# A change to a kernel

A Trainium2 kernel in Tile for eight cores. Each change is traced through the code before it is run; then its result is given, and at the end why.

## The inputs

From the reference program:

~~~python
kernel_name = 'mk_adj_resnorm_d2_adj_r2_4374d4'
_drawn_inputs = setup_float32
def setup_float32(seed: int=0):
    np.random.seed(seed)
    _w = jnp.asarray
    def _rec_inputs():
        import jax
        import jax.numpy as jnp
        _gk = jax.random.key(0)
        x = 7.22e-05 + 1 * jax.random.normal(jax.random.fold_in(_gk, 1), (1354, 512), jnp.float32)
        _a = jax.random.bernoulli(jax.random.fold_in(_gk, 2), 0.0118168, (1354, 1354))
        _a = jnp.logical_or(_a, jnp.eye(1354, dtype=bool))
        _af = _a.astype(jnp.float32)
        _af = _af * jax.random.uniform(jax.random.fold_in(_gk, 3), (1354, 1354), jnp.float32, 0.05, 1)
        adj = _af
        return (x, adj)
    x, adj = _rec_inputs()
    def _L0_gnn_setup():
        import jax, jax.numpy as jnp
        import numpy as np
        N = 4096
        IN_FEATURES = 512
        OUT_FEATURES = 512
        key = jax.random.key(0)
        k_x, k_adj, k_w, k_b = jax.random.split(key, 4)
        x = jax.random.normal(k_x, (N, IN_FEATURES), dtype=jnp.float32)
        adj = jax.random.uniform(k_adj, (N, N), dtype=jnp.float32)
        stdv = 1.0 / np.sqrt(OUT_FEATURES)
        weight = jax.random.uniform(k_w, (IN_FEATURES, OUT_FEATURES), dtype=jnp.float32, minval=-stdv, maxval=stdv)
        bias = jax.random.uniform(k_b, (OUT_FEATURES,), dtype=jnp.float32, minval=-stdv, maxval=stdv)
        return {'x': x, 'adj': adj, 'weight': weight, 'bias': bias}
    _L0_gnn_all = _L0_gnn_setup()
    _L0_gnn_in = {k: v for k, v in _L0_gnn_all.items() if k in ('weight', 'bias')}
    del _L0_gnn_all
    def _L1_gnn_setup():
        import jax, jax.numpy as jnp
        import numpy as np
        N = 4096
        D = 512
        def adjacent_mat(adj):
            adj = adj + jnp.eye(adj.shape[0], dtype=adj.dtype)
            deg = jnp.sum(adj, axis=1)
            dinv = jnp.where(deg > 0, deg ** (-0.5), 0.0).astype(adj.dtype)
            return dinv[:, None] * adj * dinv[None, :]
        key = jax.random.key(0)
        k1, k2 = jax.random.split(key)
        x = jax.random.normal(k1, (N, D), dtype=jnp.float32)
        Coefficient2 = 1e-08 * jnp.ones((N, N), dtype=jnp.float32)
        A = jax.random.uniform(k2, (N, N), dtype=jnp.float32)
        return {'x': x, 'Coefficient2': Coefficient2, 'A': A}
    _L1_gnn_all = _L1_gnn_setup()
    _L1_gnn_in = {k: v for k, v in _L1_gnn_all.items() if k in ()}
    del _L1_gnn_all
    return {'x': x, 'adj': adj, 'L0_gnn_weight': _L0_gnn_in['weight'], 'L0_gnn_bias': _L0_gnn_in['bias']}
def setup_float32(seed=0):
    import zlib
    import numpy as np
    out = dict(_drawn_inputs(seed))
    spreads = {}
    factors = {}
    for name, (base, spread) in spreads.items():
        noise = np.random.default_rng([zlib.crc32(name.encode()), seed]).standard_normal(out[name].shape)
        drawn = base * np.exp(spread * noise) if base else spread * noise
        out[name] = jnp.asarray(drawn.astype(out[name].dtype))
    for name, factor in factors.items():
        out[name] = (out[name] * factor).astype(out[name].dtype)
    return out
def setup_inputs():
    return {k: jnp.asarray(v).astype(jnp.bfloat16) for k, v in setup_float32(0).items()}
~~~

## The kernel

This version passes the check below.

~~~python
import numpy as np
from concourse import mybir
import concourse.bass as bass
from concourse.masks import make_identity
ACT = mybir.ActivationFunctionType
ALU = mybir.AluOpType
AX = mybir.AxisListType
N = 1354
D = 512
H = 256
L = 171
ST = 169
MT = [(0, 128), (128, 43)]
KN = [128] * 10 + [88]
CH = [slice(0, H), slice(H, D)]
def input_shard_spec():
    return {}
def kernel(tc, ins, outs):
    nc = tc.nc
    bf = mybir.dt.bfloat16
    f32 = mybir.dt.float32
    A, x, W, b = ins["adj"], ins["x"], ins["L0_gnn_weight"], ins["L0_gnn_bias"]
    out = outs[0]
    G = [list(range(8))]
    mask_np = np.ones((88, 1), np.float32)
    for R in range(7):
        mask_np[R * 11 + 9] = 0
        mask_np[R * 11 + 10] = 0
    mask_d = nc.inline_tensor(mask_np)
    tmask_np = np.ones((8, 43), np.float32)
    tmask_np[:7, 41:] = 0
    tmask_d = nc.inline_tensor(tmask_np)
    def dram(h, off, dims):
        return bass.AP(tensor=h[:, :].tensor, offset=off, ap=[list(d) for d in dims])
    def sub(t, off, dims):
        a = t[:]
        return bass.AP(tensor=a.tensor, offset=a.offset + off, ap=[list(a.ap[0])] + [list(d) for d in dims])
    with (
        tc.sbuf_pool(name="sb", bufs=1) as sb,
        tc.psum_pool(name="ps", bufs=1) as ps,
    ):
        def pt_bank(shape, dt):
            return ps.tile(shape, dt, name="pt", bufs=3)
        def pu_bank():
            return ps.tile([128, 512], f32, name="pu", bufs=5)
        def pair(nm, dt, w=D):
            return [sb.tile([m, w], dt, name=f"{nm}{i}") for i, (_, m) in enumerate(MT)]
        arow = pair("arow", bf, N)
        xrow = pair("xrow", bf)
        xm = [sb.tile([128, 2, D], bf, name=f"xm{j}") for j in range(4)]
        xt = sb.tile([128, 2, D], bf, name="xt")
        xz = sb.tile([88, D], bf, name="xz")
        acol = sb.tile([128, 10, L], bf, name="acol")
        acolz = sb.tile([88, L], bf, name="acolz")
        ws = [sb.tile([128, 2, D], bf, name=f"ws{j}") for j in range(2)]
        bs = sb.tile([1, D], bf, name="bs")
        mask = sb.tile([88, 1], f32, name="mask")
        tmk = sb.tile([43, 1], f32, name="tmk")
        tmb = sb.tile([43, 1], bf, name="tmb")
        ones = sb.tile([128, 128], bf, name="ones")
        epst = sb.tile([128, 1], f32, name="epst")
        warm = sb.tile([128, 1], f32, name="warm")
        ident = sb.tile([128, 128], bf, name="ident")
        arp = [sb.tile([m, 3, 128], bf, name=f"arp{i}") for i, (_, m) in enumerate(MT)]
        art = sb.tile([128, 10, L], bf, name="art")
        artz = sb.tile([88, L], bf, name="artz")
        asum = sb.tile([128, 10, L], bf, name="asum")
        asumz = sb.tile([88, L], bf, name="asumz")
        ut = sb.tile([128, 4, L], bf, name="ut")
        rsum = sb.tile([128, 2], f32, name="rsum")
        cpart = sb.tile([128, 32], f32, name="cpart")
        junk = sb.tile([43, N], bf, name="junk")
        cpm = sb.tile([128, 8, 2], f32, name="cpm")
        cpt = sb.tile([43, 8, 2], f32, name="cpt")
        dd = sb.tile([128, 2], f32, name="dd")
        dg = sb.tile([128, 2], f32, name="dg")
        dinv = sb.tile([128, 2], f32, name="dinv")
        dhalf = sb.tile([128, 2], f32, name="dhalf")
        x1 = pair("x1", f32)
        zd = pair("zd", f32)
        zr = pair("zr", bf)
        tr = pair("tr", bf)
        orow = pair("or", bf)
        zm = [sb.tile([128, 8, H], bf, name=f"zm{h}") for h in range(2)]
        zt = [sb.tile([128, 2, H], bf, name=f"zt{h}") for h in range(2)]
        zz = [sb.tile([88, H], bf, name=f"zz{h}") for h in range(2)]
        tm = [sb.tile([128, 8, H], bf, name=f"tm{h}") for h in range(2)]
        tt = [sb.tile([128, 2, H], bf, name=f"tt{h}") for h in range(2)]
        tz = [sb.tile([88, H], bf, name=f"tz{h}") for h in range(2)]
        o0 = sb.tile([128, 8, D], bf, name="o0")
        o1 = sb.tile([43, 8, D], bf, name="o1")
        Z = (zm, zt, zz)
        T = (tm, tt, tz)
        shared = [t[:] for t in zm + zt + zz + tm + tt + tz + [o0, o1, cpm, cpt]]
        with (
            tc.collective(replica_groups=G, shared_outs=shared, sems=7) as cc,
            tc.manual_schedule(),
        ):
            xv = x[:1352, :].rearrange("(r l) f -> l r f", r=8)
            nc.sync.dma_start(out=xm[0][:], in_=xv[0:128, 0:2, :])
            pid = nc.sync.partition_id()
            for i, (o, m) in enumerate(MT):
                nc.sync.dma_start(out=arow[i][:], in_=A[bass.ds(pid * ST + o, m), :])
            nc.sync.dma_start(out=tmk[:], in_=tmask_d[bass.ds(pid, 1), :].rearrange("a l -> l a"))
            for j in range(1, 4):
                nc.sync.dma_start(out=xm[j][:], in_=xv[0:128, 2 * j:2 * j + 2, :])
            for k in range(2):
                nc.sync.dma_start(out=xt[:, k, :], in_=dram(x, (128 + 16 * k) * D, [[ST * D, 8], [D, 16], [1, D]]))
            nc.sync.dma_start(out=xz[:], in_=dram(x, 160 * D, [[ST * D, 8], [D, 11], [1, D]]))
            for i, (o, m) in enumerate(MT):
                nc.sync.dma_start(out=xrow[i][:], in_=x[bass.ds(pid * ST + o, m), :])
            for j in range(2):
                nc.sync.dma_start(out=ws[j][:], in_=W[256 * j:256 * j + 256, :].rearrange("(k p) f -> p k f", p=128))
            nc.scalar.dma_start(out=bs[:], in_=b[:].unsqueeze(0))
            nc.scalar.dma_start(out=mask[:], in_=mask_d[:, :])
            nc.vector.memset(ones[:], 1.0)
            nc.vector.memset(epst[:], 1e-5)
            nc.vector.memset(rsum[:], 0.0)
            nc.vector.memset(dd[:], 0.0)
            nc.scalar.activation(warm[:], epst[:], ACT.Sqrt)
            make_identity(nc, ident[:])
            def spin(n, w=None):
                r = ones[:] if w is None else w
                pw = pt_bank([128, 512], f32)
                for _ in range(n):
                    nc.tensor.matmul(pw[:, :r.shape[-1]], lhsT=ones[:], rhs=r, start=True, stop=True)
            spin(40)
            def arT_in(i, q):
                return arow[i][:, ST * q:ST * q + 128] if q < 8 else arp[i][:, q - 8, :KN[q]]
            def perm(i):
                nc.vector.tensor_copy(arp[i][:, 0:2, :].rearrange("p q (r s) -> p q r s", r=8), sub(arow[i], 128, [[16, 2], [ST, 8], [1, 16]]))
                nc.vector.tensor_copy(arp[i][:, 2, 0:88].rearrange("p (r s) -> p r s", r=8), sub(arow[i], 160, [[ST, 8], [1, 11]]))
            perm(0)
            nc.vector.tensor_copy(tmb[:], tmk[:])
            perm(1)
            for gs in ((0, 1, 2), (3, 4, 5)):
                pts = [pt_bank([128, 2, 256], f32) for _ in gs]
                for i, (o, m) in enumerate(MT):
                    for g, pt in zip(gs, pts):
                        for k, q in enumerate((2 * g, 2 * g + 1)):
                            if q < 11:
                                nc.tensor.matmul(pt[:KN[q], k, o:o + m], lhsT=arT_in(i, q), rhs=ident[:m, :m], start=True, stop=True)
                for g, pt in zip(gs, pts):
                    if g == 5:
                        nc.vector.tensor_scalar(artz[:], pt[:88, 0, :L], mask[:], None, op0=ALU.mult)
                    elif g % 2 == 0:
                        nc.scalar.copy(art[:, 2 * g:2 * g + 2, :], pt[:, :, :L])
                    else:
                        nc.vector.tensor_copy(art[:, 2 * g:2 * g + 2, :], pt[:, :, :L])
            pc = pu_bank()
            for i, (o, m) in enumerate(MT):
                for i2, (o2, m2) in enumerate(MT):
                    for S in range(8):
                        cc_ = 16 * i2 + 2 * S + i
                        nc.tensor.matmul(pc[:m2, cc_:cc_ + 1], lhsT=arow[i][:, ST * S + o2:ST * S + o2 + m2],
                                         rhs=(ones[:, 0:1] if i == 0 else tmb[:]), start=True, stop=True)
            nc.scalar.copy(cpart[:, 0:16], pc[:, 0:16])
            nc.scalar.copy(cpart[:43, 16:32], pc[:43, 16:32])
            nc.vector.tensor_reduce(rsum[:, 0:1], arow[0][:], axis=AX.X, op=ALU.add)
            nc.scalar.activation(junk[:], arow[1][:], ACT.Copy, accum_out=rsum[:43, 1:2])
            cc.remote_dma_broadcast_einops(cpm[:], cpart[:, 0:16].rearrange("p (r f) -> p r f", f=2), remote_sem=cc.sems[6], rearrange="R p S f -> S p R f")
            cc.remote_dma_broadcast_einops(cpt[:], cpart[:43, 16:32].rearrange("p (r f) -> p r f", f=2), remote_sem=cc.sems[6], rearrange="R p S f -> S p R f")
            nc.gpsimd.memset(acol[0:1, 0, 0:1], 0.0)
            nc.gpsimd.memset(acol[0:1, 8, 0:1], 0.0)
            av = A[:1352, :].rearrange("(r l) f -> l r f", r=8)
            nc.sync.dma_start(out=acol[:, 0:8, :], in_=av[0:128, :, bass.ds(pid * ST, L)])
            for k in range(2):
                nc.sync.dma_start(out=acol[:, 8 + k, :], in_=A[:1352, :].rearrange("(r l) f -> r l f", r=8)[:, 128 + 16 * k:144 + 16 * k, bass.ds(pid * ST, L)])
            nc.sync.dma_start(out=acolz[:], in_=bass.AP(tensor=A[:, :].tensor, offset=A[160:161, bass.ds(pid * ST, L)].offset, ap=[[ST * N, 8], [N, 11], [1, L]]))
            def AT(q):
                return art[:, q, :] if q < 10 else artz[:]
            def AS(q):
                return asum[:, q, :] if q < 10 else asumz[:]
            def xk(q, ft):
                c = slice(ft * 128, ft * 128 + 128)
                if q < 8:
                    return xm[q // 2][:, q % 2, c]
                return xt[:, q - 8, c] if q < 10 else xz[:, c]
            pu = [pu_bank() for _ in range(4)]
            for q in range(8):
                for ft in range(4):
                    nc.tensor.matmul(pu[ft][:, :L], lhsT=xk(q, ft), rhs=AT(q), start=(q == 0), stop=False)
            for ft in range(4):
                for q in range(8, 11):
                    nc.tensor.matmul(pu[ft][:, :L], lhsT=xk(q, ft), rhs=AT(q), start=False, stop=(q == 10))
                if ft % 2:
                    nc.scalar.copy(ut[:, ft, :], pu[ft][:, :L])
                else:
                    nc.vector.tensor_copy(ut[:, ft, :], pu[ft][:, :L])
            cc.wait_inc(cc.sems[6], 32, acquire=[cpm[:], cpt[:]])
            nc.vector.tensor_reduce(dd[:, 0:1], cpm[:], axis=AX.XY, op=ALU.add)
            nc.vector.tensor_reduce(dd[:43, 1:2], cpt[:], axis=AX.XY, op=ALU.add)
            nc.vector.tensor_tensor(dd[:], dd[:], rsum[:], op=ALU.add)
            nc.vector.tensor_scalar(dd[:], dd[:], 0.5, 1.0, op0=ALU.mult, op1=ALU.add)
            nc.vector.tensor_scalar(dg[:], dd[:], 0.0, None, op0=ALU.is_gt)
            nc.vector.tensor_scalar(dd[:], dd[:], 1e-30, None, op0=ALU.max)
            nc.scalar.activation(dd[:], dd[:], ACT.Sqrt)
            nc.vector.reciprocal(dd[:], dd[:])
            nc.vector.tensor_tensor(dinv[:], dd[:], dg[:], op=ALU.mult)
            nc.vector.tensor_scalar(dhalf[:], dinv[:], 0.5, None, op0=ALU.mult)
            grp = []
            for k in range(2):
                grp.append((pu_bank()[:, 0:H], 0, 128, CH[k]))
            grp.append((pu_bank()[:43, :], 128, 43, slice(0, D)))
            for p, o, m, c in grp:
                nc.tensor.matmul(p, lhsT=ident[:m, :m], rhs=xrow[0 if o == 0 else 1][:, c], start=True, stop=False)
                nc.tensor.matmul(p, lhsT=ones[:1, :m], rhs=bs[:, c], start=False, stop=False)
            for p, o, m, c in grp:
                for ft in range(4):
                    nc.tensor.matmul(p, lhsT=ut[:, ft, o:o + m], rhs=ws[ft // 2][:, ft % 2, c], start=False, stop=(ft == 3))
            hh = [[grp[0][0], grp[1][0]], [grp[2][0][:, c] for c in CH]]
            def ln_small(st, i, m, nm):
                mv = sb.tile([m, 2], f32, name=f"mv{nm}{i}")
                rs = sb.tile([m, 1], f32, name=f"rs{nm}{i}")
                nb = sb.tile([m, 1], f32, name=f"nb{nm}{i}")
                nc.vector.bn_aggr(mv[:], st[:])
                nc.scalar.activation(rs[:], mv[:, 1:2], ACT.Sqrt, bias=epst[:m])
                nc.vector.reciprocal(rs[:], rs[:])
                nc.vector.scalar_tensor_tensor(nb[:], mv[:, 0:1], -1.0, rs[:], op0=ALU.mult, op1=ALU.mult)
                return rs, nb
            lns = []
            for i, (o, m) in enumerate(MT):
                st = sb.tile([m, 2, 6], f32, name=f"sta{i}")
                for k in range(2):
                    nc.vector.bn_stats(st[:, k, :], hh[i][k])
                rs, nb = ln_small(st, i, m, "a")
                lns.append((rs, nb))
                rd = sb.tile([m, 1], f32, name=f"rd{i}")
                nd = sb.tile([m, 1], f32, name=f"nd{i}")
                nc.vector.tensor_tensor(rd[:], rs[:], dinv[:m, i:i + 1], op=ALU.mult)
                nc.vector.tensor_tensor(nd[:], nb[:], dinv[:m, i:i + 1], op=ALU.mult)
                nc.vector.tensor_scalar(zr[i][:, 0:H], hh[i][0], rd[:], nd[:], op0=ALU.mult, op1=ALU.add)
                nc.scalar.activation(zr[i][:, H:D], hh[i][1], ACT.Identity, bias=nd[:], scale=rd[:])
            def send(src, fam, h, sem):
                fm, ft_, fz = fam
                c = CH[h]
                cc.remote_dma_broadcast_einops(fm[h][:], src[0][:, c], remote_sem=sem, repeat="R p f -> S p R f")
                cc.remote_dma_broadcast_einops(ft_[h][:], src[1][0:32, c], remote_sem=sem, repeat="R (q s) f -> S (R s) q f", sizes={"s": 16})
                cc.remote_dma_broadcast_einops(fz[h][:], src[1][32:43, c], remote_sem=sem, repeat="R s f -> S (R s) f")
            def recv(fam, h, sem):
                cc.wait_inc(sem, 48, acquire=[t[h][:] for t in fam])
            def kt(fam, h, q):
                fm, ft_, fz = fam
                return fm[h][:, q, :] if q < 8 else (ft_[h][:, q - 8, :] if q < 10 else fz[h][:])
            for h in range(2):
                send(zr, Z, h, cc.sems[h])
            for h in range(2):
                recv(Z, h, cc.sems[h])
            nc.vector.tensor_tensor(asum[:], art[:], acol[:], op=ALU.add)
            nc.vector.scalar_tensor_tensor(asumz[:], acolz[:], mask[:], artz[:], op0=ALU.mult, op1=ALU.add)
            for i, (o, m) in enumerate(MT):
                nc.scalar.activation(zd[i][:], zr[i][:], ACT.Copy, scale=dinv[:m, i:i + 1])
            for i, (o, m) in enumerate(MT):
                rs, nb = lns[i]
                for k, c in enumerate(CH):
                    nc.scalar.activation(x1[i][:, c], hh[i][k], ACT.Identity, bias=nb[:], scale=rs[:])
            spin(9, xm[0][:, 0, :])
            def mains(p, mat, fam, h):
                for q in range(11):
                    nc.tensor.matmul(p, lhsT=mat(q)[:, 0:128], rhs=kt(fam, h, q), start=(q == 0), stop=(q == 10))
            def tails(mat, fam, h, nm):
                pa = pu_bank()
                sa = sb.tile([128, 2, 43], bf, name=f"sa{nm}{h}")
                pb = pt_bank([43, H], f32)
                for g in range(2):
                    for q in range(11):
                        nc.tensor.matmul(pa[:, g * 64:g * 64 + 43], lhsT=kt(fam, h, q)[:, g * 128:g * 128 + 128], rhs=mat(q)[:, 128:L], start=(q == 0), stop=(q == 10))
                nc.scalar.copy(sa[:], pa[:, 0:128].rearrange("p (g c) -> p g c", g=2)[:, :, 0:43])
                for g in range(2):
                    nc.tensor.matmul(pb[:, g * 128:g * 128 + 128], lhsT=sa[:, g, :], rhs=ident[:], start=True, stop=True)
                return pb
            for h in range(2):
                c = CH[h]
                p2 = pu_bank()
                mains(p2[:, :H], AS, Z, h)
                nc.vector.scalar_tensor_tensor(tr[0][:, c], p2[:, :H], dhalf[:, 0:1], zd[0][:, c], op0=ALU.mult, op1=ALU.add)
                pb = tails(AS, Z, h, "t")
                nc.vector.scalar_tensor_tensor(tr[1][:, c], pb[:], dhalf[:43, 1:2], zd[1][:, c], op0=ALU.mult, op1=ALU.add)
            for h in range(2):
                send(tr, T, h, cc.sems[2 + h])
            for h in range(2):
                recv(T, h, cc.sems[2 + h])
            spin(4, xm[0][:, 0, :])
            py = [pu_bank(), pu_bank()]
            stb = [sb.tile([m, 2, 6], f32, name=f"stb{i}") for i, (_, m) in enumerate(MT)]
            def fin(i, p, h):
                nc.vector.tensor_tensor(x1[i][:, CH[h]], p, x1[i][:, CH[h]], op=ALU.add)
                nc.vector.bn_stats(stb[i][:, h, :], x1[i][:, CH[h]])
            def norm(i, m):
                rs, nb = ln_small(stb[i], i, m, "b")
                nc.scalar.activation(orow[i][:, 0:H], x1[i][:, 0:H], ACT.Identity, bias=nb[:], scale=rs[:])
                nc.vector.tensor_scalar(orow[i][:, H:D], x1[i][:, H:D], rs[:], nb[:], op0=ALU.mult, op1=ALU.add)
            mains(py[0][:, :H], AT, T, 0)
            fin(0, py[0][:, :H], 0)
            pb0 = tails(AT, T, 0, "y")
            mains(py[1][:, :H], AT, T, 1)
            fin(0, py[1][:, :H], 1)
            norm(0, 128)
            fin(1, pb0[:], 0)
            pb1 = tails(AT, T, 1, "y")
            fin(1, pb1[:], 1)
            norm(1, 43)
            cc.remote_dma_broadcast_einops(o0[:], orow[0][:], remote_sem=cc.sems[4], repeat="R p f -> S p R f")
            cc.remote_dma_broadcast_einops(o1[:], orow[1][:], remote_sem=cc.sems[5], repeat="R p f -> S p R f")
            cc.wait_inc(cc.sems[4], 16, acquire=[o0[:]])
            cc.wait_inc(cc.sems[5], 16, acquire=[o1[:]])
        ov = out[:1352, :].rearrange("(r l) f -> l r f", r=8)
        nc.sync.dma_start(out=ov[0:128], in_=o0[:])
        nc.scalar.dma_start(out=ov[128:169], in_=o1[:41])
        nc.sync.dma_start(out=out[1352:1354, :], in_=o1[41:43, 7, :])
~~~

## The check

Each version is built for the chip and then run in the instruction-level simulator with its race detector on. The run must end, and the outputs must be finite and agree with the reference within bounds. A version can fail by a data race, a semaphore race, a deadlock, NaN or inf, wrong values, a read of memory that it has not written, or a refusal by the build. The simulator fills memory that was never written with NaN and refuses most reads of bytes that still belong to an earlier tile. Tile gives a tile its slot at its first write; tiles of one tag take their slots in the order in which the code first writes them, while other ready work may be reordered; a deadlock over slots is found when the kernel is built.

## Change 1, to the kernel above

~~~diff
--- before.py
+++ after.py
@@ -2,6 +2,7 @@
 from concourse import mybir
 import concourse.bass as bass
 from concourse.masks import make_identity
+from concourse.libnrt import PhysicalAddress, get_dma_mask_from_physical, logical_to_physical_core_id
 ACT = mybir.ActivationFunctionType
 ALU = mybir.AluOpType
 AX = mybir.AxisListType
@@ -67,11 +68,12 @@
         asum = sb.tile([128, 10, L], bf, name="asum")
         asumz = sb.tile([88, L], bf, name="asumz")
         ut = sb.tile([128, 4, L], bf, name="ut")
-        rsum = sb.tile([128, 2], f32, name="rsum")
+        one_f = sb.tile([128, 1], f32, name="one_f")
         cpart = sb.tile([128, 32], f32, name="cpart")
         junk = sb.tile([43, N], bf, name="junk")
-        cpm = sb.tile([128, 8, 2], f32, name="cpm")
-        cpt = sb.tile([43, 8, 2], f32, name="cpt")
+        rsum = sb.tile([128, 2], f32, name="rsum")
+        cpx = sb.tile([128, 8, 2], f32, name="cpx")
+        cpy = sb.tile([43, 8, 2], f32, name="cpy")
         dd = sb.tile([128, 2], f32, name="dd")
         dg = sb.tile([128, 2], f32, name="dg")
         dinv = sb.tile([128, 2], f32, name="dinv")
@@ -91,7 +93,7 @@
         o1 = sb.tile([43, 8, D], bf, name="o1")
         Z = (zm, zt, zz)
         T = (tm, tt, tz)
-        shared = [t[:] for t in zm + zt + zz + tm + tt + tz + [o0, o1, cpm, cpt]]
+        shared = [t[:] for t in zm + zt + zz + tm + tt + tz + [o0, o1, cpx, cpy]]
         with (
             tc.collective(replica_groups=G, shared_outs=shared, sems=7) as cc,
             tc.manual_schedule(),
@@ -115,6 +117,7 @@
             nc.scalar.dma_start(out=mask[:], in_=mask_d[:, :])
             nc.vector.memset(ones[:], 1.0)
             nc.vector.memset(epst[:], 1e-5)
+            nc.vector.memset(one_f[:], 1.0)
             nc.vector.memset(rsum[:], 0.0)
             nc.vector.memset(dd[:], 0.0)
             nc.scalar.activation(warm[:], epst[:], ACT.Sqrt)
@@ -125,6 +128,10 @@
                 for _ in range(n):
                     nc.tensor.matmul(pw[:, :r.shape[-1]], lhsT=ones[:], rhs=r, start=True, stop=True)
             spin(40)
+            def spin2():
+                pw = pu_bank()
+                for _ in range(9):
+                    nc.tensor.matmul(pw[:, 0:128], lhsT=ones[:], rhs=ones[:], start=True, stop=True)
             def arT_in(i, q):
                 return arow[i][:, ST * q:ST * q + 128] if q < 8 else arp[i][:, q - 8, :KN[q]]
             def perm(i):
@@ -140,6 +147,7 @@
                         for k, q in enumerate((2 * g, 2 * g + 1)):
                             if q < 11:
                                 nc.tensor.matmul(pt[:KN[q], k, o:o + m], lhsT=arT_in(i, q), rhs=ident[:m, :m], start=True, stop=True)
+                spin2()
                 for g, pt in zip(gs, pts):
                     if g == 5:
                         nc.vector.tensor_scalar(artz[:], pt[:88, 0, :L], mask[:], None, op0=ALU.mult)
@@ -147,6 +155,21 @@
                         nc.scalar.copy(art[:, 2 * g:2 * g + 2, :], pt[:, :, :L])
                     else:
                         nc.vector.tensor_copy(art[:, 2 * g:2 * g + 2, :], pt[:, :, :L])
+            def AT(q):
+                return art[:, q, :] if q < 10 else artz[:]
+            def AS(q):
+                return asum[:, q, :] if q < 10 else asumz[:]
+            def xk(q, ft):
+                c = slice(ft * 128, ft * 128 + 128)
+                if q < 8:
+                    return xm[q // 2][:, q % 2, c]
+                return xt[:, q - 8, c] if q < 10 else xz[:, c]
+            def u_part(q):
+                for ft in range(4):
+                    nc.tensor.matmul(pu[ft][:, :L], lhsT=xk(q, ft), rhs=AT(q), start=(q == 0), stop=False)
+            pu = [pu_bank() for _ in range(4)]
+            for q in range(4):
+                u_part(q)
             pc = pu_bank()
             for i, (o, m) in enumerate(MT):
                 for i2, (o2, m2) in enumerate(MT):
@@ -158,8 +181,8 @@
             nc.scalar.copy(cpart[:43, 16:32], pc[:43, 16:32])
             nc.vector.tensor_reduce(rsum[:, 0:1], arow[0][:], axis=AX.X, op=ALU.add)
             nc.scalar.activation(junk[:], arow[1][:], ACT.Copy, accum_out=rsum[:43, 1:2])
-            cc.remote_dma_broadcast_einops(cpm[:], cpart[:, 0:16].rearrange("p (r f) -> p r f", f=2), remote_sem=cc.sems[6], rearrange="R p S f -> S p R f")
-            cc.remote_dma_broadcast_einops(cpt[:], cpart[:43, 16:32].rearrange("p (r f) -> p r f", f=2), remote_sem=cc.sems[6], rearrange="R p S f -> S p R f")
+            cc.remote_dma_broadcast_einops(cpx[:], cpart[:, 0:16].rearrange("p (r f) -> p r f", f=2), remote_sem=cc.sems[6], rearrange="R p S f -> S p R f")
+            cc.remote_dma_broadcast_einops(cpy[:], cpart[:43, 16:32].rearrange("p (r f) -> p r f", f=2), remote_sem=cc.sems[6], rearrange="R p S f -> S p R f")
             nc.gpsimd.memset(acol[0:1, 0, 0:1], 0.0)
             nc.gpsimd.memset(acol[0:1, 8, 0:1], 0.0)
             av = A[:1352, :].rearrange("(r l) f -> l r f", r=8)
@@ -167,19 +190,8 @@
             for k in range(2):
                 nc.sync.dma_start(out=acol[:, 8 + k, :], in_=A[:1352, :].rearrange("(r l) f -> r l f", r=8)[:, 128 + 16 * k:144 + 16 * k, bass.ds(pid * ST, L)])
             nc.sync.dma_start(out=acolz[:], in_=bass.AP(tensor=A[:, :].tensor, offset=A[160:161, bass.ds(pid * ST, L)].offset, ap=[[ST * N, 8], [N, 11], [1, L]]))
-            def AT(q):
-                return art[:, q, :] if q < 10 else artz[:]
-            def AS(q):
-                return asum[:, q, :] if q < 10 else asumz[:]
-            def xk(q, ft):
-                c = slice(ft * 128, ft * 128 + 128)
-                if q < 8:
-                    return xm[q // 2][:, q % 2, c]
-                return xt[:, q - 8, c] if q < 10 else xz[:, c]
-            pu = [pu_bank() for _ in range(4)]
-            for q in range(8):
-                for ft in range(4):
-                    nc.tensor.matmul(pu[ft][:, :L], lhsT=xk(q, ft), rhs=AT(q), start=(q == 0), stop=False)
+            for q in range(4, 8):
+                u_part(q)
             for ft in range(4):
                 for q in range(8, 11):
                     nc.tensor.matmul(pu[ft][:, :L], lhsT=xk(q, ft), rhs=AT(q), start=False, stop=(q == 10))
@@ -187,28 +199,52 @@
                     nc.scalar.copy(ut[:, ft, :], pu[ft][:, :L])
                 else:
                     nc.vector.tensor_copy(ut[:, ft, :], pu[ft][:, :L])
-            cc.wait_inc(cc.sems[6], 32, acquire=[cpm[:], cpt[:]])
-            nc.vector.tensor_reduce(dd[:, 0:1], cpm[:], axis=AX.XY, op=ALU.add)
-            nc.vector.tensor_reduce(dd[:43, 1:2], cpt[:], axis=AX.XY, op=ALU.add)
-            nc.vector.tensor_tensor(dd[:], dd[:], rsum[:], op=ALU.add)
-            nc.vector.tensor_scalar(dd[:], dd[:], 0.5, 1.0, op0=ALU.mult, op1=ALU.add)
-            nc.vector.tensor_scalar(dg[:], dd[:], 0.0, None, op0=ALU.is_gt)
-            nc.vector.tensor_scalar(dd[:], dd[:], 1e-30, None, op0=ALU.max)
-            nc.scalar.activation(dd[:], dd[:], ACT.Sqrt)
-            nc.vector.reciprocal(dd[:], dd[:])
-            nc.vector.tensor_tensor(dinv[:], dd[:], dg[:], op=ALU.mult)
-            nc.vector.tensor_scalar(dhalf[:], dinv[:], 0.5, None, op0=ALU.mult)
+            hh = [[], []]
             grp = []
-            for k in range(2):
-                grp.append((pu_bank()[:, 0:H], 0, 128, CH[k]))
-            grp.append((pu_bank()[:43, :], 128, 43, slice(0, D)))
-            for p, o, m, c in grp:
-                nc.tensor.matmul(p, lhsT=ident[:m, :m], rhs=xrow[0 if o == 0 else 1][:, c], start=True, stop=False)
+            for i, (o, m) in enumerate(MT):
+                for k in range(2):
+                    p = pu_bank()[:m, 0:H]
+                    hh[i].append(p)
+                    grp.append((p, i, o, m, CH[k]))
+            for p, i, o, m, c in grp:
+                nc.tensor.matmul(p, lhsT=ident[:m, :m], rhs=xrow[i][:, c], start=True, stop=False)
                 nc.tensor.matmul(p, lhsT=ones[:1, :m], rhs=bs[:, c], start=False, stop=False)
-            for p, o, m, c in grp:
+            for p, i, o, m, c in grp:
                 for ft in range(4):
                     nc.tensor.matmul(p, lhsT=ut[:, ft, o:o + m], rhs=ws[ft // 2][:, ft % 2, c], start=False, stop=(ft == 3))
-            hh = [[grp[0][0], grp[1][0]], [grp[2][0][:, c] for c in CH]]
+            cc.wait_inc(cc.sems[6], 32, acquire=[cpx[:], cpy[:]])
+            nc.vector.tensor_reduce(dd[:, 0:1], cpx[:], axis=AX.XY, op=ALU.add)
+            nc.vector.tensor_reduce(dd[:43, 1:2], cpy[:], axis=AX.XY, op=ALU.add)
+            nc.vector.tensor_tensor(dd[:], dd[:], rsum[:], op=ALU.add)
+            nc.vector.tensor_scalar(dg[:], dd[:], -1.99999988, None, op0=ALU.max)
+            nc.scalar.activation(dg[:], dg[:], ACT.Sqrt, bias=one_f[:], scale=0.5)
+            st = [sb.tile([m, 2, 6], f32, name=f"sta{i}") for i, (_, m) in enumerate(MT)]
+            mv = [sb.tile([m, 2], f32, name=f"mva{i}") for i, (_, m) in enumerate(MT)]
+            rs, nb, rd, nd = [[sb.tile([m, 1], f32, name=f"{nm}a{i}") for i, (_, m) in enumerate(MT)] for nm in ("rs", "nb", "rd", "nd")]
+            def sq(i):
+                nc.vector.bn_aggr(mv[i][:], st[i][:])
+                nc.scalar.activation(rs[i][:], mv[i][:, 1:2], ACT.Sqrt, bias=epst[:MT[i][1]])
+            def zscale(i):
+                m = MT[i][1]
+                nc.vector.reciprocal(rs[i][:], rs[i][:])
+                nc.vector.tensor_tensor(rd[i][:], rs[i][:], dinv[:m, i:i + 1], op=ALU.mult)
+                nc.vector.scalar_tensor_tensor(nd[i][:], mv[i][:, 0:1], -1.0, rd[i][:], op0=ALU.mult, op1=ALU.mult)
+                nc.scalar.activation(zr[i][:, H:D], hh[i][1], ACT.Identity, bias=nd[i][:], scale=rd[i][:])
+                nc.vector.tensor_scalar(zr[i][:, 0:H], hh[i][0], rd[i][:], nd[i][:], op0=ALU.mult, op1=ALU.add)
+            nc.vector.bn_stats(st[0][:, 0, :], hh[0][0])
+            nc.vector.reciprocal(dg[:], dg[:])
+            nc.vector.tensor_scalar(dd[:], dd[:], -2.0, None, op0=ALU.is_gt)
+            nc.vector.bn_stats(st[0][:, 1, :], hh[0][1])
+            sq(0)
+            nc.vector.tensor_tensor(dinv[:], dg[:], dd[:], op=ALU.mult)
+            nc.vector.tensor_scalar(dhalf[:], dinv[:], 0.5, None, op0=ALU.mult)
+            nc.vector.bn_stats(st[1][:, 0, :], hh[1][0])
+            zscale(0)
+            nc.vector.bn_stats(st[1][:, 1, :], hh[1][1])
+            sq(1)
+            nc.vector.scalar_tensor_tensor(nb[0][:], mv[0][:, 0:1], -1.0, rs[0][:], op0=ALU.mult, op1=ALU.mult)
+            zscale(1)
+            nc.vector.scalar_tensor_tensor(nb[1][:], mv[1][:, 0:1], -1.0, rs[1][:], op0=ALU.mult, op1=ALU.mult)
             def ln_small(st, i, m, nm):
                 mv = sb.tile([m, 2], f32, name=f"mv{nm}{i}")
                 rs = sb.tile([m, 1], f32, name=f"rs{nm}{i}")
@@ -218,19 +254,6 @@
                 nc.vector.reciprocal(rs[:], rs[:])
                 nc.vector.scalar_tensor_tensor(nb[:], mv[:, 0:1], -1.0, rs[:], op0=ALU.mult, op1=ALU.mult)
                 return rs, nb
-            lns = []
-            for i, (o, m) in enumerate(MT):
-                st = sb.tile([m, 2, 6], f32, name=f"sta{i}")
-                for k in range(2):
-                    nc.vector.bn_stats(st[:, k, :], hh[i][k])
-                rs, nb = ln_small(st, i, m, "a")
-                lns.append((rs, nb))
-                rd = sb.tile([m, 1], f32, name=f"rd{i}")
-                nd = sb.tile([m, 1], f32, name=f"nd{i}")
-                nc.vector.tensor_tensor(rd[:], rs[:], dinv[:m, i:i + 1], op=ALU.mult)
-                nc.vector.tensor_tensor(nd[:], nb[:], dinv[:m, i:i + 1], op=ALU.mult)
-                nc.vector.tensor_scalar(zr[i][:, 0:H], hh[i][0], rd[:], nd[:], op0=ALU.mult, op1=ALU.add)
-                nc.scalar.activation(zr[i][:, H:D], hh[i][1], ACT.Identity, bias=nd[:], scale=rd[:])
             def send(src, fam, h, sem):
                 fm, ft_, fz = fam
                 c = CH[h]
@@ -251,9 +274,8 @@
             for i, (o, m) in enumerate(MT):
                 nc.scalar.activation(zd[i][:], zr[i][:], ACT.Copy, scale=dinv[:m, i:i + 1])
             for i, (o, m) in enumerate(MT):
-                rs, nb = lns[i]
                 for k, c in enumerate(CH):
-                    nc.scalar.activation(x1[i][:, c], hh[i][k], ACT.Identity, bias=nb[:], scale=rs[:])
+                    nc.scalar.activation(x1[i][:, c], hh[i][k], ACT.Identity, bias=nb[i][:], scale=rs[i][:])
             spin(9, xm[0][:, 0, :])
             def mains(p, mat, fam, h):
                 for q in range(11):
@@ -300,11 +322,19 @@
             pb1 = tails(AT, T, 1, "y")
             fin(1, pb1[:], 1)
             norm(1, 43)
-            cc.remote_dma_broadcast_einops(o0[:], orow[0][:], remote_sem=cc.sems[4], repeat="R p f -> S p R f")
-            cc.remote_dma_broadcast_einops(o1[:], orow[1][:], remote_sem=cc.sems[5], repeat="R p f -> S p R f")
-            cc.wait_inc(cc.sems[4], 16, acquire=[o0[:]])
-            cc.wait_inc(cc.sems[5], 16, acquire=[o1[:]])
-        ov = out[:1352, :].rearrange("(r l) f -> l r f", r=8)
-        nc.sync.dma_start(out=ov[0:128], in_=o0[:])
-        nc.scalar.dma_start(out=ov[128:169], in_=o1[:41])
-        nc.sync.dma_start(out=out[1352:1354, :], in_=o1[41:43, 7, :])
+            for arm in tc.SwitchCoreId([mybir.EngineType.Pool]):
+                rank = arm.logical % 8
+                base = arm.logical - rank
+                phys = [logical_to_physical_core_id(base % 128 + r, arm.node_id_4, trn_type="TRN2") for r in range(8)]
+                masks = [get_dma_mask_from_physical(p, phys[0]) for p in phys]
+                pa = PhysicalAddress.from_phys(phys[0], node_id=arm.node_id_4)
+                for i, dst in enumerate((o0, o1)):
+                    cc.remote_dma(dst[:, rank, :], orow[i][:], remote_sem=cc.sems[4 + i], pid=pa.pnc, routing_id=pa.rid, dma_engine_mask=masks[rank])
+                if rank == 0:
+                    for i, dst in enumerate((o0, o1)):
+                        cc.wait_inc(cc.sems[4 + i], sum(bin(k).count("1") for k in masks), acquire=[dst[:]])
+            ov = out[:1352, :].rearrange("(r l) f -> l r f", r=8)
+            with tc.If(pid == 0):
+                nc.sync.dma_start(out=ov[0:128], in_=o0[:])
+                nc.sync.dma_start(out=ov[128:169], in_=o1[:41])
+                nc.sync.dma_start(out=out[1352:1354, :], in_=o1[41:43, 7, :])
~~~

### Trace

1. Hunks in diff order.
- Import of `PhysicalAddress`, `get_dma_mask_from_physical`, `logical_to_physical_core_id`.
- `one_f` [128,1] is added; `rsum` moves; `cpm/cpt` become `cpx/cpy`, also in `shared`.
- `memset(one_f, 1.0)` on the vector engine.
- `spin2` defined and called once per `gs` group: tag `pu`, nine matmuls each.
- `AT/AS/xk/u_part` and `pu` move up; q 0..3 run before `pc`, q 4..7 after the `acol` loads.
- `hh` becomes four `pu` tiles, not three; the `sems[6]` wait moves below the `hh` matmuls; the degree arithmetic is rewritten.
- The first layer norm is interleaved by hand (`sq`, `zscale`); `x1` reads `nb[i]`, `rs[i]`.
- The last broadcasts become `remote_dma` to one core, with the waits inside `if rank == 0` and the stores under `tc.If(pid == 0)`.

2. Renamed buffers. `cpx[:]` and `cpy[:]` are the destinations of the two sends, are in `shared`, are named in `acquire`, and are the inputs of both `tensor_reduce` lines. No `cpm` or `cpt` remains. The increments on `sems[6]` are still two broadcasts of 16, so 32 is met exactly. The reduces follow the acquire, so moving the wait exposes nothing: the `hh` matmuls read `ut`, `xrow`, `bs`, `ws` and none of the received bytes.

3. `pu` slots, five banks. First writes in order: `spin2` slot 0, `spin2` slot 1, `pu[0..2]` slots 2, 3, 4, `pu[3]` slot 0, `pc` slot 1. The four `hh` tiles then need the slot of `pc`, which the `cpart` copies free, and three of the slots of `pu[0..3]`. The slots of `pu[0..3]` are freed by the `ut` copies, two on ScalarE and two on VectorE, all earlier in the code than the first `hh` matmul. The copies wait on matmuls up to q=10, earlier on TensorE. Could a copy sit behind something that needs an `hh` tile? Ahead of it stand the setup work, the `cpart` copies, the row sums and the `art` copies, none of which needs an `hh` tile; the `sems[6]` wait comes after. No cycle is formed.

4. Later slots. `p2` for h=0 takes the slot that the four `hh` tiles leave free. `pa` takes the slot of `hh[0][0]`, so it needs `hh[0][0]` finished. Its last reader is the `x1` activation, written before `spin(9, ...)`; that activation needs `nb[0]` and `rs[0]`, which depend on nothing later. `p2` for h=1 and its `pa` then likely take the next `hh` slots, likewise freed by `x1`. The last `hh` slot to come free is that of `hh[1][1]`, whose last reader is the final `x1` activation. So four held `hh` banks leave one free just until `x1` runs, and that one is enough.

5. `pt` slots are unchanged: `spin(40)` one tile, then three and three. The second group waits on the evacuation of the first, and `spin2` stands before those evacuations only in text; it uses another tag and other engines do not wait for it. Its tile is written and never read, and it reads `ones`, set by the memset.

6. Split accumulation. Is it safe that `pu` groups stay open while `pc` runs? `pc` issues `start=True` in slot 1 and the groups are in slots 2, 3, 4, 0. The Trainium skill's PSUM page limits the clearing of bits to the bank of the output and the quadrants written, so the open groups keep theirs. q=0 has start, q 1..7 neither, q 8..10 end with stop at 10: eleven terms, each once. `art[:, 0..3]` comes from g=0 and g=1, both in the first `gs` group; `xm[0]`, `xm[1]` are loaded. `pu` is bound before the first `u_part` call.

7. `hh` halves. Each group is ident (start), bias, four `ws` terms, 256 columns in its own bank. Rows 43 with `ident[:43,:43]` and `ut[:, ft, 128:171]` match `xrow[1]`. Both halves of i=1 now lie in different banks, so ScalarE on `hh[i][1]` and VectorE on `hh[i][0]` in `zscale` meet in none. During ScalarE's read of `hh[0][1]`, VectorE goes on to `hh[1][1]`, again another bank.

8. Degrees. Old: d = 0.5·s+1, gate d>0, clamp, root, reciprocal. New: clamp s at -1.99999988, then `Sqrt(0.5*s + one_f)`; at the clamp this is about 6e-8, above zero. The gate s > -2 equals d > 0. `dd` keeps s until the in-place `is_gt`, which follows the `max` that read it. For rows 43..127 of column 1, s = 0 by the two memsets, giving 1. `one_f[:]` is an fp32 [128,1] pointer bias, written early. Values agree.

9. Layer norm order. VectorE: stats of 0, reciprocal of `dg`, gate, stats, `bn_aggr`, `dinv`, `dhalf`, stats of tile 1, `zscale(0)`, stats, `bn_aggr`, `nb[0]`, `zscale(1)`, `nb[1]`. ScalarE: root of `dg`, root of `rs[0]`, `zr[0]` upper, root of `rs[1]`, `zr[1]` upper. Each input precedes its reader. `nb[0]` reads `rs[0]` after its reciprocal inside `zscale(0)`; `nb[1]` likewise. `nd = -mean*rd` equals the former `nb*dinv`. Names `rsa0`, `nba0`, `mva0` do not meet `ln_small`'s `b` names.

10. Final gather. Each rank writes `dst[:, rank, :]` of core `phys[0]`; the eight ranks fill slots 0..7, rank 0 included. Shapes: [128,512] from `orow[0]`, [43,512] from `orow[1]`. The receiver waits for the sum of set bits over all eight masks, computed from the same `masks` list that each sender indexes with its own rank. A broadcast gives 16 per receiver, two per source; whether each mask has two bits is not printed, but sent and expected counts come from one list. Other ranks are sent no increments on `sems[4]`, `sems[5]`, and their arms hold no `wait_inc`.

11. Are the stores ordered after arrival? `acquire=[dst[:]]` names `o0` and `o1`, and the sync DMAs read them afterwards in the same context. The acquire sits in an arm of a Pool switch, and how that joins the sync engine's `If` is not printed. The two conditions select the same core if `pid` is the rank. `pid` was read by `nc.sync`, and the scalar store has moved to `nc.sync`, so the branch holds sync work only.

12. Output on ranks 1..7 is no longer written by them. Whether the check reads only rank 0's `out` is not shown; before, every core wrote identical whole outputs. If it read the others, unwritten DRAM would be NaN. No printed line says that it does.

13. Weighing. Slots, accumulation, arithmetic and counts close. The riskiest new access is the store from `o0` under `tc.If(pid == 0)`, closed on printed lines by the wait with `acquire=[dst[:]]`. Residual risk is the unprinted switch behaviour and the seven unwritten outputs. The forecast is a pass.

Verdict before the run: it passes the check (chance of passing: 75 in 100).

### Result

The version passed the check.

## Why change 1 passed

A near version read memory that it had not written, or went out of bounds:

~~~text
concourse.bass_interp.WorkerFailure: Worker process crashed during simulation: 1 (exit code 1), 2 (exit code 1), 3 (exit code 1), 4 (exit code 1), 5 (exit code 1), 8 (exit code 1)
Worker 1 raised RuntimeError: Attempt to read data for sbuf tensor rsum_134 (id: 38) accessed memory that's partially uninitialized
(The other workers' errors are in this exception's `raised`, and on stderr.)
~~~

From that version to this one:

~~~diff
--- before.py
+++ after.py
@@ -119,4 +119,5 @@
             nc.vector.memset(epst[:], 1e-5)
             nc.vector.memset(one_f[:], 1.0)
+            nc.vector.memset(rsum[:], 0.0)
             nc.vector.memset(dd[:], 0.0)
             nc.scalar.activation(warm[:], epst[:], ACT.Sqrt)
~~~

The version holds because `nc.vector.memset(rsum[:], 0.0)` writes the whole [128, 2] tile early on. Later writes fill only part of it: `tensor_reduce` fills column 0, and `accum_out=rsum[:43, 1:2]` fills 43 rows of column 1. The add `nc.vector.tensor_tensor(dd[:], dd[:], rsum[:], op=ALU.add)` reads both columns on all 128 rows, so rows 43 to 127 of column 1 (85 values) depend on the memset alone.

The near version differs only by lacking that line, and its message names `rsum_134` as "partially uninitialized". The message does not name the reading instruction; the add is the only printed line that reads `rsum`. The rule, from the check, is that a version can fail by a read of memory that it has not written.

In the printed code those 85 lanes go no further than elementwise work: apart from the full-width `dhalf` line, every use of `dinv` and `dhalf` column 1 is cut to 43 rows. What a chip would do without the line is not shown.

The final gather holds as well. Here `wait_inc` itself holds no engine, but later reads of its `acquire` buffers wait for the count. A read after the switch joins waits for the largest total over the arms, so the stores of `o0` and `o1` follow the arrivals.

The trace in hindsight. The forecast was right. Step 8 decided the place the near version broke: "s = 0 by the two memsets" covers rows 43 to 127 of column 1, where `accum_out` writes only 43 rows. Step 13 ranked the store from `o0` as the riskiest access and did not mention `rsum`.

Step 11 left open how the Pool switch joins the sync `If`; the settled rule on arm totals closes it. Step 12 left open whether ranks 1 to 7 must write `out`; the pass shows that this check accepts their not writing it. Step 10 left the bits per mask unprinted but compared sent and expected counts from one list, which stands.

To carry over. When a change reorganises the setup of a partly written tile, compare the rows and columns each writer covers with the full extent of the later read, and keep the memset that fills the rest even where those lanes are never used.
